# A change to a kernel

A Trainium2 kernel in raw Bass. Each change is traced through the code before it is run; then its result is given, and at the end why.

## The inputs

From the reference program:

~~~python
kernel_name = 'mk_xattn_ffn_d1_seqx_r2_e5b600'
~~~

The reference program's inputs, by name, type and shape:

~~~text
x: float32 [16, 224, 512]
ctx_768: float32 [16, 750, 384]
mask_BxS2_bk0: bool [16, 750]
L0_xattn_W_q: float32 [512, 512]
L0_xattn_W_k: float32 [384, 512]
L0_xattn_W_v: float32 [384, 512]
L0_xattn_W_o: float32 [512, 512]
L0_xattn_b_o: float32 [512]
L0_ffn_Wr: float32 [512, 8]
L0_ffn_W1: float32 [8, 512, 2048]
L0_ffn_W2: float32 [8, 2048, 512]
~~~

## The kernel

This version passes the check below. Parts that the changes do not touch are left out, as marked.

~~~python
from contextlib import ExitStack
import concourse.bass as bass
from concourse import mybir
F32 = mybir.dt.float32
F32R = mybir.dt.float32r
I32 = mybir.dt.int32
U32 = mybir.dt.uint32
U8 = mybir.dt.uint8
ALU = mybir.AluOpType
ACT = mybir.ActivationFunctionType
AX = mybir.AxisListType
B, S, D = 16, 224, 512
SK, DC = 750, 384
H, DH = 8, 64
E, F = 8, 2048
NTOK = B * S
CAP = 1120
R = 112
NT = NTOK // R
KC = 125
NKEY = 2 * KC
DCH, CCH = D // 128, DC // 128
# ... lines 23 to 27 left out
TP = 4
CAPT = (CAP + 127) // 128
# ... lines 30 to 35 stand in the diff
def wait_unless_first(engine, sem, value):
    if not isinstance(value, int) or value > 0:
        engine.wait_ge(sem, value)
def held(engine, passed, sem, value):
    engine.wait_ge(sem, value)
# ... lines 41 to 70 stand in the diff
            pool.wait_ge(cleared, 1)
            pool.affine_select(out=T["ident"][:], in_=T["ident"][:], compare_op=ALU.not_equal, fill=1.0, base=0,
                               pattern=[[-1, 128]], channel_multiplier=1).then_inc(ident_done, 1)
            pool.memset(T["mhalf"][:], -0.5).then_inc(ident_done, 1)
# ... lines 75 to 111 stand in the diff
HITER = sum(k in SPLIT for k, _ in ITER_ORDER)
LAST_ORDER = ITER_ORDER[:8] + ITER_ORDER[16:20] + ITER_ORDER[22:26] + ITER_ORDER[27:]
# ... lines 114 to 141 left out
def attention_short(nc, T, A):
    with ExitStack() as ctx:
        def sb(name, shape, dt=F32):
            return ctx.enter_context(nc.sbuf_tensor(name, shape, dt))
        def psum(name):
            return ctx.enter_context(nc.psum_tensor(name, [128, 512], F32))
        def sem(name):
            return ctx.enter_context(nc.semaphore(name))
        x_sb, c_sb = sb("x_sb", [R, TP, D]), sb("c_sb", [KC, TP, DC])
        m_sb, mb = sb("m_sb", [R, 2, NKEY], U8), sb("mask_bias", [R, 2, NKEY])
        xr = sb("x_res", [R, TP, D])
        xn2 = sb("xn2", [R, TP, D])
        xT = [sb(f"xT_{k}", [128, DCH, TP * R], F32R) for k in ("hi", "lo")]
        cT = [sb(f"cT_{k}", [128, CCH, TP * KC], F32R) for k in ("hi", "lo")]
        qz = [[sb(f"q{h}_{k}", [128, 2, TP * R], F32R) for k in ("hi", "lo")] for h in range(2)]
        kT = [sb(f"k_{k}", [128, 2, TP * KC], F32R) for k in ("hi", "lo")]
        v_sb = [sb(f"v_{k}", [KC, TP, HP, 192], F32R) for k in ("hi", "lo")]
        P = sb("probs", [R, 4, 2, NKEY])
# ... lines 160 to 165 stand in the diff
        st2, mv2, rs2 = sb("st2", [R, TP, 6]), sb("mv2", [R, TP, 2]), sb("rs2", [R, TP])
# ... lines 167 to 174 left out
        st1_done, var1, eps1, rs1_done, xn_done = sem("st1_done"), sem("var1"), sem("eps1"), sem("rs1_done"), sem("xn_done")
# ... lines 176 to 181 stand in the diff
            return v[:, b, :, SK // KC - 2:SK // KC, :].rearrange("o r c d -> (o r) c d")
        def m_row(p, b):
            v = A["mask"].rearrange("(q b) k -> q b k", b=2)[bass.ds(p, 1)]
# ... lines 185 to 189 left out
        def bank(p, nxt, kind, i):
# ... lines 191 to 197 left out
        block = ctx.enter_context(nc.Block())
        @block.sync
        def _(sp):
            def load_front(p):
                sp.dma_start(x_sb[:], rows(A["x"], p)).then_inc(x_in, 16)
                for b in range(2):
                    sp.dma_start(c_sb[:, 2 * b:2 * b + 2, :], c_rows(p, b)).then_inc(c_in, 16)
            def load_mask(p):
                for b in range(2):
                    sp.dma_start(m_sb[:, b, :], m_row(p, b)).then_inc(m_in, 16)
            def iteration(p, nxt):
                sp.dma_start(xr[:], rows(A["x"], p)).then_inc(xr_in, 16)
                if nxt:
                    sp.wait_ge(proj_mm, NPRO if isinstance(p, int) and p == 0 else ring(p - 1, True, "fc", 2) + 1)
                    load_front(p + 1)
                    sp.wait_ge(mbias, p + 1)
                    load_mask(p + 1)
                sp.wait_ge(proj_done, ring(p, nxt, "wo", TP - 1) + 1)
                sp.dma_start(rows(A["out"][0:NTOK, :], p), xr[:]).then_inc(x2_out, 16)
                sp.wait_ge(xn2_done, TP * p + TP)
                sp.dma_start(rows(A["xn2"], p), xn2[:]).then_inc(xn2_out, 16)
                sp.wait_ge(x2_out, 16 * p + 16)
# ... lines 220 to 225 stand in the diff
            iteration(NPAIR - 1, False)
        @block.gpsimd
        def _(pool):
            def rstd(n, var_sem, mv, rs, e_sem, out_sem, cols):
                pool.wait_ge(var_sem, n)
                nc.gpsimd.tensor_tensor(rs, mv, T["eps"][0:R, 0:cols], ALU.add).then_inc(e_sem, 1)
                pool.wait_ge(e_sem, n)
                nc.gpsimd.tensor_tensor(rs, rs, T["mhalf"][0:R, 0:cols], ALU.pow).then_inc(out_sem, 1)
            def front_ln(n):
                rstd(n, var1, mv1[:, :, 1], rs1[:, :], eps1, rs1_done, TP)
            def iteration(p, nxt):
                pool.wait_ge(xr_in, 16 * p + 16)
                for t in range(TP):
                    nc.gpsimd.tensor_tensor(xr[:, t, :], xr[:, t, :], T["bias"][:], ALU.add).then_inc(biased, 1)
                for u in range(NU):
                    pool.wait_ge(recip, NU * p + u + 1)
                    nc.gpsimd.tensor_tensor(P[:, u % 4], P[:, u % 4], rsum[:, u % 4, :].unsqueeze(2).to_broadcast([R, 2, NKEY]),
                                            ALU.mult).then_inc(normed, 1)
                    if nxt and u == TP:
                        front_ln(p + 2)
                for t in range(TP):
                    rstd(TP * p + t + 1, var2, mv2[:, t, 1:2], rs2[:, t:t + 1], eps2, rs2_done, 1)
            front_ln(1)
            iteration(0, True)
            with pool.Fori(1, NPAIR - 1) as p:
                iteration(p, True)
            iteration(NPAIR - 1, False)
        @block.scalar
        def _(act):
            def split_hi(p, nxt, kind, i):
# ... lines 256 to 267 left out
                else:
                    nc.scalar.activation(kT[0][:, i % 2, :], src[:, 0:TP * KC], ACT.Copy).then_inc(proj_hi, 1)
            def iteration(p, nxt):
                for kind, i in split_steps(nxt):
# ... lines 272 to 280 left out
                    elif kind == "t":
                        act.wait_ge(t_mm, NU * p + i + 1)
                        nc.scalar.activation(pT[0][:, i % 2, :], psT[i % 2][0:KC, 0:2 * S], ACT.Copy).then_inc(pt_hi, 1)
                    elif kind == "o" and i % 2:
# ... lines 285 to 294 stand in the diff
            iteration(NPAIR - 1, False)
        @block.vector
        def _(dve):
# ... lines 298 to 331 left out
            def mask_bias(n):
                dve.wait_ge(m_in, 32 * n)
                nc.vector.tensor_scalar(mb[:], m_sb[:], 1.0, BIG, ALU.subtract, ALU.mult).then_inc(mbias, 1)
                dve.wait_ge(mbias, n)
# ... lines 336 to 342 left out
                nc.vector.tensor_tensor(xr[:, t, :], bank(p, nxt, "wo", t)[0:R, :], xr[:, t, :], ALU.add).then_inc(proj_done, 1)
# ... lines 344 to 351 left out
            def iteration(p, nxt):
                for kind, i in steps(nxt):
# ... lines 354 to 393 left out
                    elif kind == "tt":
                        dve.wait_ge(proj_mm, ring(p, nxt, "tt", i) + 1)
                        src = bank(p, nxt, "tt", i)[:, 0:DCH * R].rearrange("p (c r) -> p c r", c=DCH)
                        nc.vector.tensor_copy(x2T[:, :, i * R:(i + 1) * R], src).then_inc(proj_done, 1)
# ... lines 398 to 405 left out
            for h, rows_ in ((0, slice(64, 128)), (1, slice(0, 64))):
                for k in range(2):
# ... lines 408 to 421 stand in the diff
            iteration(NPAIR - 1, False)
        @block.tensor
        def _(pe):
            ident = T["ident"]
            def product(out, stationary, moving, n, first=True, last=True):
                for c in range(n):
                    for j, (a, b) in enumerate(((0, 0), (0, 1), (1, 0))):
                        mm = nc.tensor.matmul(out, stationary(a, c), moving(b, c), start=first and c == 0 and j == 0,
# ... lines 430 to 436 stand in the diff
                at = ring(p, nxt, kind, i)
# ... lines 438 to 443 stand in the diff
                        mm = nc.tensor.transpose(out[:, t * R:(t + 1) * R], x_sb[:, t, i * 128:(i + 1) * 128], ident[0:R, 0:R])
# ... lines 445 to 448 left out
                elif kind == "v":
                    if i == 0:
                        pe.wait_ge(proj_done, ring(p, nxt, "fc", CCH - 1) + 1)
# ... lines 452 to 474 left out
            def iteration(p, nxt):
                for kind, i in steps(nxt):
                    hp, b, h = i // 4, (i // 2) % 2, i % 2
                    if kind == "s":
                        if i == 0:
                            first = isinstance(p, int) and p == 0
# ... lines 481 to 485 left out
                        for it in range(2):
                            at = b * S + it * R
# ... lines 488 to 500 left out
                    elif kind == "o":
# ... lines 502 to 506 left out
                        mm = product(psO[(i // 2) % 2][:, 0:S], lambda k, c: v_sb[k][:, 2 * b + c, hp, h * DH:h * DH + 128],
                                     lambda k, c: pT[k][:, i % 2, c * S:(c + 1) * S], 2, first=h == 0, last=h == 1)
                        if h:
# ... lines 510 to 517 stand in the diff
                iteration(p, True)
# ... lines 519 to 529 left out
def attention_general(nc, T, A):
    with ExitStack() as ctx:
        def sb(name, shape, dt=F32):
            return ctx.enter_context(nc.sbuf_tensor(f"g_{name}", shape, dt))
        def sem(name):
# ... lines 535 to 542 stand in the diff
        qT, kT, v_sb = sb("qT", [DH, 2 * R]), sb("kT", [DH, SK]), sb("v", [KC, NK, D])
        pT, o_sb, oT, x2T = sb("pT", [KC, NK, R]), sb("o", [R, 2, D]), sb("oT", [128, DCH, R]), sb("x2T", [128, DCH, R])
# ... lines 545 to 547 left out
        w_in, x_in, c_in, m_in, xr_in, out_done, xn2_out = (sem("w_in"), sem("x_in"), sem("c_in"), sem("m_in"), sem("xr_in"),
# ... lines 549 to 554 left out
        TAKEN = N - 2
# ... lines 556 to 565 stand in the diff
                sp.dma_start(x_sb[:], rows(A["x"])).then_inc(x_in, 16)
                sp.dma_start(xr[:], rows(A["x"])).then_inc(xr_in, 16)
                sp.dma_start(c_sb[:], A["ctx"].rearrange("q (c r) d -> q r c d", r=KC)[bass.ds(b, 1)]
                             .rearrange("o r c d -> (o r) c d")).then_inc(c_in, 16)
                sp.dma_start(m_sb[:], A["mask"][bass.ds(b, 1), :].partition_broadcast(R)).then_inc(m_in, 16)
                sp.wait_ge(x2_done, 2 * b + 2)
                sp.dma_start(rows(A["out"][0:NTOK, :]), xr[:]).then_inc(out_done, 16)
                sp.wait_ge(xn2_done, 2 * b + 2)
                sp.dma_start(rows(A["xn2"]), xn2[:]).then_inc(xn2_out, 16)
                sp.wait_ge(out_done, 16 * b + 16)
                held(sp, passed, xn2_out, 16 * b + 16)
        @block.gpsimd
        def _(pool):
            def rstd(n, cols, v, r):
                pool.wait_ge(var, n)
                nc.gpsimd.tensor_tensor(r, v, T["eps"][0:R, 0:cols], ALU.add).then_inc(eps, 1)
                pool.wait_ge(eps, n)
                nc.gpsimd.tensor_tensor(r, r, T["mhalf"][0:R, 0:cols], ALU.pow).then_inc(rs_done, 1)
            with pool.Fori(0, B) as b:
                rstd(3 * b + 1, 2, mv[:, :, 1], rs[:, :])
                for it in range(2):
                    rstd(3 * b + it + 2, 1, mv[:, it, 1:2], rs[:, it:it + 1])
        @block.scalar
        def _(act):
            with act.Fori(0, B) as b:
                for i in range(2 * H):
                    act.wait_ge(masked, 2 * H * b + i + 1)
                    nc.scalar.activation(P[:], P[:], ACT.Exp, bias=nmin[:, 2:3], scale=-1.0, accum_out=ssum[:, 0:1]).then_inc(exped, 1)
        @block.vector
        def _(dve):
# ... lines 596 to 669 left out
        def _(pe):
# ... lines 671 to 676 left out
            with pe.Fori(0, B) as b:
                for n, (kind, i, it) in enumerate(ORDER):
# ... lines 679 to 686 left out
                    elif kind == "cT":
                        pe.wait_ge(c_in, 16 * b + 16)
                        for j in range(NK):
                            at = j % (NK // 2) * KC
# ... lines 691 to 703 left out
                    elif kind == "pT":
                        for j in range(NK):
                            at = j % (NK // 2) * R
# ... lines 707 to 720 left out
def each_expert(ap):
    return ap.unsqueeze(1).to_broadcast([R, E, NT])
def each_token(ap):
# ... lines 724 to 730 stand in the diff
        def sem(name):
            return ctx.enter_context(nc.semaphore(name))
        z, probs, rest = sb("z", [R, E, NT]), sb("router_probs", [R, E, NT]), sb("rest", [R, E, NT])
# ... lines 734 to 736 left out
        red, cnt, over = sb("red", [R, 4, NT]), sb("cnt", [R, E]), sb("over", [1, 2])
        more = sb("more_f", [1, E, NBLK])
        ps = ctx.enter_context(nc.psum_tensor("count_ps", [128, 512], F32))
# ... lines 740 to 745 stand in the diff
            nc.gpsimd.iota(id_i[:], pattern=[[R, NT]], base=0, channel_multiplier=1).then_inc(iotas, 1)
            nc.gpsimd.iota(iota_i[:], pattern=[[1, 128]], base=0, channel_multiplier=0).then_inc(iotas, 1)
            nc.gpsimd.iota(iota_t[:], pattern=[[1, CAPT]], base=0, channel_multiplier=0).then_inc(iotas, 1)
            nc.gpsimd.iota(dump_i[:], pattern=[[128, CAPT]], base=NTOK, channel_multiplier=1).then_inc(iotas, 1)
            nc.gpsimd.memset(T["ones_m"][:], 1.0).then_inc(consts, 1)
            nc.gpsimd.memset(T["after"][:], 1.0).then_inc(consts, 1)
            nc.gpsimd.memset(T["not_first"][:], 1.0).then_inc(consts, 1)
            pool.wait_ge(consts, 3)
# ... lines 754 to 759 stand in the diff
            def then(ins):
# ... lines 761 to 772 left out
            nc.vector.tensor_tensor(z[:], logits[:], each_expert(red[:, 0, :]), ALU.subtract).then_inc(shifted, 1)
# ... lines 774 to 803 left out
        @block.scalar
# ... lines 805 to 810 stand in the diff
            pe.wait_ge(step, T["router_steps"] - 3)
            nc.tensor.matmul(ps[0:R, 0:E], T["ones_m"][:], cnt[:], start=True, stop=True).then_inc(counted, 1)
def threshold(nc, T):
    with ExitStack() as ctx:
        def sb(name, shape, dt=F32):
            return ctx.enter_context(nc.sbuf_tensor(name, shape, dt))
        def sem(name):
            return ctx.enter_context(nc.semaphore(name))
        low, cand, bit, add_i = sb("low", [R, E], I32), sb("cand", [R, E], I32), sb("bit", [R, E], I32), sb("add_i", [R, E], I32)
        take, cnt, quota = sb("take", [R, E]), sb("tcnt", [R, E]), sb("quota", [R, E])
        ge, above, tie, before = sb("ge", [R, E, NT]), sb("above", [R, E, NT]), sb("tie", [R, E, NT]), sb("before_t", [R, E, NT])
# ... lines 822 to 824 left out
        SETUP, PER = 2, 7
        block = ctx.enter_context(nc.Block())
        @block.vector
        def _(dve):
# ... lines 829 to 833 left out
            with dve.Fori(0, BITS) as i:
                at = SETUP + PER * i
# ... lines 836 to 860 left out
        def _(pe):
            with pe.Fori(0, BITS + 1) as i:
                pe.wait_ge(part, i + 1)
                nc.tensor.matmul(ps[0:R, 0:E], T["ones_m"][:], cnt[:], start=True, stop=True).then_inc(counted, 1)
            pe.wait_ge(part, BITS + 2)
            nc.tensor.matmul(ps[0:R, 0:E * NT], T["after"][:], flat(tie[:]), start=True, stop=False)
            nc.tensor.matmul(ps[0:R, 0:E * NT], T["ones_m"][:], flat(before[:]), start=False, stop=True).then_inc(ranked, 1)
        @block.gpsimd
        def _(pool):
            pool.wait_ge(step, SETUP + PER * BITS + 9)
        @block.scalar
        def _(act):
            act.wait_ge(step, SETUP + PER * BITS + 9)
# ... lines 874 to 883 stand in the diff
def experts(nc, T, A):
    with ExitStack() as ctx:
        def sb(name, shape, dt=F32):
            return ctx.enter_context(nc.sbuf_tensor(name, shape, dt))
        def psum(name):
# ... lines 889 to 897 stand in the diff
        onehot, moves = sb("onehot", [R, 2, QUART, 128], F32R), sb("moves", [R, NT, CAPT, 4], F32R)
        eq_t, before, pos_i = sb("eq_t", [R, NT, CAPT]), sb("before", [R, E, NT]), sb("pos_i", [R, 2, E, NT], I32)
        slot, gsum = sb("slot", [128, CAPT, 4]), sb("gsum", [128, 3, CAPT])
        gid = [sb(f"gid_{k}", [128, CAPT], I32) for k in ("next", "now")]
# ... lines 902 to 909 stand in the diff
        y_mm, y_done = sem("y_mm"), sem("y_done")
# ... lines 911 to 913 left out
        eq_done, passed, cleared = sem("eq_done"), sem("passed"), sem("y_cleared")
        SLOT_STEPS = 5
        block = ctx.enter_context(nc.Block())
        def cols(k):
            return sum(tile_rows(k, t) for t in range(BLK))
        def refresh(k, f):
            if k == NBLK - 1 and f >= 2:
                return (f - 2) // 2, 2 * (f % 2)
# ... lines 922 to 949 stand in the diff
            def gather(k, ids, sem, value):
                held(pool, passed, sem, value)
                for t in range(BLK):
                    n = tile_rows(k, t)
                    c = TILES[k][t]
                    nc.gpsimd.indirect_dma_start(
                        out=xg[0:n, t, :], out_offset=None, in_=A["xn2"],
                        in_offset=bass.IndirectOffsetOnAxis(ap=ids[0:n, c:c + 1].bitcast(U32), axis=0)).then_inc(gathered, 16)
# ... lines 958 to 965 left out
            def expert(e, nxt):
# ... lines 967 to 970 left out
                if nxt:
                    pool.wait_ge(slots_next, e + 2)
# ... lines 973 to 978 stand in the diff
                expert(e, True)
# ... lines 980 to 988 stand in the diff
                    nc.scalar.activation(xT[0][:, c, 0:cols(k)], psX[c % 2][:, 0:cols(k)], ACT.Copy).then_inc(x_hi, 1)
            def expert(e, nxt):
                for k in range(NBLK):
                    for f in range(FCH):
                        act.wait_ge(h_mm, STEPS * e + FCH * k + f + 1)
                        nc.scalar.activation(hT[0][:, f % 2, 0:cols(k)], psH[f % 2][:, 0:cols(k)], ACT.Relu).then_inc(h_hi, 1)
                        r = refresh(k, f)
# ... lines 996 to 1007 stand in the diff
                expert(e, True)
# ... lines 1009 to 1017 stand in the diff
                    nc.vector.tensor_tensor(xT[1][:, c, 0:cols(k)], psX[c % 2][:, 0:cols(k)], f32(xT[0][:, c, 0:cols(k)]),
                                            ALU.subtract).then_inc(x_lo, 1)
            def slot_moves(e):
                nc.vector.tensor_tensor(eq_t[:], T["iota_t"][:].unsqueeze(1).to_broadcast([R, NT, CAPT]),
                                        T["slot_tile"][:, bass.ds(e, 1), :].rearrange("p o t -> p (o t)").unsqueeze(2)
                                        .to_broadcast([R, NT, CAPT]), ALU.is_equal).then_inc(eq_done, 1)
                dve.wait_ge(eq_done, e + 1)
                nc.vector.tensor_tensor(moves[:], eq_t[:].unsqueeze(3).to_broadcast([R, NT, CAPT, 4]),
                                        T["vals"][:, bass.ds(e, 1), :, :].rearrange("p o t v -> p (o t) v").unsqueeze(2)
                                        .to_broadcast([R, NT, CAPT, 4]), ALU.mult).then_inc(moves_done, 1)
# ... lines 1028 to 1053 left out
            def y_out(e, k):
                dve.wait_ge(y_mm, STEPS * e + FCH * (k + 1))
                dve.wait_ge(slots_now, e + 1)
                wait_unless_first(dve, scattered, 16 * (CAPT * e + BLK * k))
                for t in range(BLK):
                    n, c = tile_rows(k, t), TILES[k][t]
                    nc.vector.tensor_scalar(ys[0:n, t, :], psY[t][0:n, :], gate[1][0:n, c:c + 1], None, ALU.mult).then_inc(y_done, 1)
            def expert(e, nxt):
                for k in range(NBLK):
                    for f in range(FCH):
                        n = cols(k)
                        dve.wait_ge(h_hi, STEPS * e + FCH * k + f + 1)
                        nc.vector.scalar_tensor_tensor(out=hT[1][:, f % 2, 0:n], in0=psH[f % 2][:, 0:n], scalar=0.0,
                                                       in1=f32(hT[0][:, f % 2, 0:n]), op0=ALU.max, op1=ALU.subtract).then_inc(h_lo, 1)
# ... lines 1068 to 1074 stand in the diff
                            if f == 1:
# ... lines 1076 to 1079 left out
                                slot_ids(e + 1)
# ... lines 1081 to 1093 stand in the diff
            dve.wait_ge(prep, 2)
# ... lines 1095 to 1106 left out
            slot_moves(0)
# ... lines 1108 to 1116 stand in the diff
                expert(e, True)
            expert(E - 1, False)
        @block.tensor
        def _(pe):
# ... lines 1121 to 1126 left out
            def turn(n, k, c):
                if c == 0:
                    pe.wait_ge(gathered, 16 * BLK * (n + 1))
                if c >= 2:
                    pe.wait_ge(x_lo, DCH * n + c - 1)
                at = 0
# ... lines 1133 to 1137 left out
            def hidden(e, k, f, n):
# ... lines 1139 to 1145 stand in the diff
                        range(DCH), True, True).then_inc(h_mm, 1)
            def output(e, k, f, tiles):
                pe.wait_ge(h_lo, STEPS * e + FCH * k + f + 1)
                if f == 0:
                    wait_unless_first(pe, y_done, CAPT * e + BLK * k)
# ... lines 1151 to 1180 left out
            def expert(e, nxt):
                for k in range(NBLK):
                    full = nc.values_load(T["more"][0:1, bass.ds(e * NBLK + k, 1)], engines=(mybir.EngineType.PE,), min_val=0,
                                          max_val=1, skip_runtime_bounds_check_because="it is a comparison's result")
                    with pe.If(full == 1):
# ... lines 1186 to 1192 stand in the diff
            for q in range(4):
# ... lines 1194 to 1199 stand in the diff
            expert(E - 1, False)
def persistent(nc, ctx):
    sb = lambda name, shape, dt=F32: ctx.enter_context(nc.sbuf_tensor(name, shape, dt))
# ... lines 1203 to 1206 left out
def routing(nc, ctx):
    sb = lambda name, shape, dt=F32: ctx.enter_context(nc.sbuf_tensor(name, shape, dt))
    return {
        "gate": sb("gate", [R, E, NT]), "has": sb("has", [R, E, NT]), "keep": sb("keep", [R, E, NT]),
        "gate_hi": sb("gate_hi", [R, E, NT], F32R), "vals": sb("vals", [R, E, NT, 4]),
        "slot_tile": sb("slot_tile", [R, E, NT]), "slot_row": sb("slot_row", [R, E, NT]), "not_first": sb("not_first", [R, E, NT]),
        "ones_m": sb("ones_m", [R, R]), "after": sb("after", [R, R]), "iota": sb("iota", [R, 128]),
# ... lines 1214 to 1219 stand in the diff
    A = dict(x=x.rearrange("b s d -> (b s) d"), ctx=ctx, mask=mask.bitcast(U8).rearrange("(b k) -> b k", b=B), wq=wq, wk=wk, wv=wv, wo=wo,
             bo=bo, wr=wr, w1=w1, w2=w2, out=out)
# ... lines 1222 to 1240 stand in the diff
_INS = ["x", "ctx_768", "mask_BxS2_bk0", "L0_xattn_W_q", "L0_xattn_W_k", "L0_xattn_W_v", "L0_xattn_W_o", "L0_xattn_b_o",
# ... lines 1242 to 1259 left out
~~~

## The check

Each version is built for the chip and then run in the instruction-level simulator with its race detector on. The run must end, and the outputs must be finite and agree with the reference within bounds. A version can fail by a data race, a semaphore race, a deadlock, NaN or inf, wrong values, a read of memory that it has not written, or a refusal by the build. The simulator fills memory that was never written with NaN and refuses most reads of bytes that still belong to an earlier tile. The race detector takes semaphore waits and drains, with what follows from them, as order. Queue order serves between TensorE's matmuls and transposes, except in the row-tile case below; on another engine it does not order a compute instruction's write after an earlier compute instruction's read, whatever the distance. It also counts as data races, when nothing orders them, two engines on one PSUM bank and 32-partition quadrant, reads included; two matmuls from different row tiles of one tiling mode into one bank and quadrant; and two Pool instructions in which different Q7 cores both read or both write the same 16 partitions, the cores being counted from each operand's start partition. A wait on an engine's compute instruction covers its earlier compute instructions. Most reads of SBUF or PSUM bytes last written under another tensor's name are refused, padding included.

## Change 1, to the kernel above

~~~diff
--- before.py
+++ after.py
@@ -30,6 +30,7 @@
 BLK = 3
 NBLK = CAPT // BLK
 FCH = F // 128
+ZCOLS = 128
 NDUMP = CAPT * 128
 def f32(ap):
     return ap.bitcast(F32)
@@ -41,30 +42,19 @@
     engine.sem_inc(passed, 1)
 def preamble(nc, T, A):
     with ExitStack() as ctx:
-        stage = ctx.enter_context(nc.sbuf_tensor("w_stage", [128, 14, D], F32))
         mrow = ctx.enter_context(nc.sbuf_tensor("mask_rows", [B, SK], U8))
         m01 = ctx.enter_context(nc.sbuf_tensor("mask_any", [B, 4], F32))
         flag_ps = ctx.enter_context(nc.psum_tensor("flag_ps", [128, 512], F32))
         sem = lambda n: ctx.enter_context(nc.semaphore(n))
-        w_in, b_in, mask_in, zero_out = sem("w_in"), sem("b_in"), sem("mask_in"), sem("zero_out")
-        hi_done, lo_done, cleared, ident_done = sem("hi_done"), sem("lo_done"), sem("cleared"), sem("ident_done")
-        flag_step, flag_sum, zeroed = sem("flag_step"), sem("flag_sum"), sem("zeroed")
-        parts = [("wq", A["wq"], DCH), ("wk", A["wk"], CCH), ("wv", A["wv"], CCH), ("wo", A["wo"], DCH)]
+        b_in, mask_in, cleared, ident_done = sem("b_in"), sem("mask_in"), sem("cleared"), sem("ident_done")
+        flag_step, flag_sum, filled = sem("flag_step"), sem("flag_sum"), sem("filled")
         block = ctx.enter_context(nc.Block())
         @block.sync
         def _(sp):
             sp.dma_start(mrow[:], A["mask"]).then_inc(mask_in, 16)
-            at = 0
-            for name, w, n in parts:
-                sp.dma_start(stage[:, at:at + n, :], w.rearrange("(c p) n -> p c n", p=128)).then_inc(w_in, 16)
-                at += n
             sp.dma_start(T["bias"][:], A["bo"].rearrange("(a n) -> a n", a=1).partition_broadcast(R)).then_inc(b_in, 16)
             sp.dma_start(T["wr"][:], A["wr"].rearrange("(c p) n -> p c n", p=128)).then_inc(b_in, 16)
-            sp.wait_ge(zeroed, 1)
-            for a in range(CAPT):
-                sp.dma_start(A["out"][NTOK + a * 128:NTOK + (a + 1) * 128, :], T["zrow"][:]).then_inc(zero_out, 16)
             sp.wait_ge(b_in, 32)
-            sp.wait_ge(zero_out, 16 * CAPT)
         @block.gpsimd
         def _(pool):
             pool.memset(T["ident"][:], 0.0).then_inc(cleared, 1)
@@ -75,37 +65,37 @@
             pool.memset(T["eps"][:], EPS).then_inc(ident_done, 1)
         @block.vector
         def _(dve):
-            nc.vector.memset(T["zrow"][:], 0.0).then_inc(zeroed, 1)
-            nc.vector.memset(T["ones"][:], 1.0).then_inc(zeroed, 1)
+            nc.vector.memset(T["zrow"][:], 0.0).then_inc(filled, 1)
+            nc.vector.memset(T["ones"][:], 1.0).then_inc(filled, 1)
             dve.wait_ge(mask_in, 16)
             nc.vector.tensor_reduce(m01[:, 0:1], mrow[:, 0:SK - NKEY], AX.X, ALU.max).then_inc(flag_step, 1)
             nc.vector.tensor_reduce(m01[:, 1:2], mrow[:, SK - NKEY:SK], AX.X, ALU.max).then_inc(flag_step, 1)
             dve.wait_ge(flag_step, 2)
             nc.vector.tensor_tensor(m01[:, 2:3], m01[:, 0:1], m01[:, 1:2], ALU.is_lt).then_inc(flag_step, 1)
-            for c in range(14):
-                dve.wait_ge(hi_done, c + 1)
-                dst = T["w_lo"][:, c, :]
-                nc.vector.tensor_tensor(dst, stage[:, c, :], f32(T["w_hi"][:, c, :]), ALU.subtract).then_inc(lo_done, 1)
             dve.wait_ge(flag_sum, 1)
             nc.vector.tensor_scalar(m01[0:1, 3:4], flag_ps[0:1, 0:1], float(B) - 0.5, None, ALU.is_gt).then_inc(flag_step, 1)
             dve.wait_ge(flag_step, 4)
             nc.vector.tensor_copy(T["flag"][:], m01[0:1, 3:4]).then_inc(flag_step, 1)
             dve.wait_ge(flag_step, 5)
-        @block.scalar
-        def _(act):
-            for c in range(14):
-                act.wait_ge(w_in, 16 * 4)
-                nc.scalar.activation(T["w_hi"][:, c, :], stage[:, c, :], ACT.Copy).then_inc(hi_done, 1)
         @block.tensor
         def _(pe):
             pe.wait_ge(flag_step, 3)
-            pe.wait_ge(zeroed, 2)
+            pe.wait_ge(filled, 2)
             nc.tensor.matmul(flag_ps[0:1, 0:1], m01[:, 2:3], T["ones"][0:B, 0:1], start=True, stop=True).then_inc(flag_sum, 1)
+def clear_dump_rows(sp, T, A):
+    for a in range(CAPT):
+        sp.dma_start(A["out"][NTOK + a * 128:NTOK + (a + 1) * 128, :].rearrange("r (a n) -> r a n", n=ZCOLS),
+                     T["zrow"][:].unsqueeze(1).to_broadcast([128, D // ZCOLS, ZCOLS])).then_inc(T["dump_cleared"], 16)
+PARTS = {"wv": (0, CCH), "wq": (CCH, DCH), "wk": (CCH + DCH, CCH), "wo": (2 * CCH + DCH, DCH)}
+WCH = 2 * (CCH + DCH)
+def chunks_before(name):
+    return PARTS[name][0] + PARTS[name][1]
 PRO_ORDER = [("fx", 0), ("fx", 1), ("fx", 2), ("fx", 3), ("fc", 0), ("fc", 1), ("fc", 2), ("v", 0), ("v", 1), ("q", 0), ("k", 0)]
 ITER_ORDER = [("v", 2), ("v", 3), ("q", 1), ("k", 1), ("q", 2), ("k", 2), ("q", 3), ("k", 3),
               ("fx", 0), ("fx", 1), ("fx", 2), ("fx", 3), ("fc", 0), ("fc", 1), ("fc", 2), ("v", 0),
               ("wo", 0), ("wo", 1), ("wo", 2), ("wo", 3), ("v", 1), ("q", 0),
               ("tt", 0), ("tt", 1), ("tt", 2), ("tt", 3), ("k", 0), ("lg", 0)]
+SPLIT_AT = {("v", 0): "wv", ("v", 1): "wq", ("q", 0): "wk"}
 NPRO, NITER = len(PRO_ORDER), len(ITER_ORDER)
 SPLIT = ("fx", "fc", "v", "q", "k")
 HPRO = NPRO
@@ -160,6 +150,10 @@
         pT = [sb(f"pT_{k}", [KC, 2, 2 * S], F32R) for k in ("hi", "lo")]
         oT = [sb(f"oT_{k}", [128, HP, TP * R], F32R) for k in ("hi", "lo")]
         x2T = sb("x2T", [128, DCH, TP * R])
+        w_raw = sb("w_raw", [128, 2, D])
+        idle = x2T[:].rearrange("p c r -> p (c r)")
+        ring_slots = [w_raw[:, 0, :], w_raw[:, 1, :]] + [idle[:, i * D:(i + 1) * D] for i in range(DCH * TP * R // D)]
+        NS = len(ring_slots)
         lgT = sb("lgT", [E, TP * R])
         nmax, ssum, rsum = sb("nmax", [R, 4, 2]), sb("ssum", [R, 4, 2]), sb("rsum", [R, 4, 2])
         st1, mv1, rs1 = sb("st1", [R, TP, 6]), sb("mv1", [R, TP, 2]), sb("rs1", [R, TP])
@@ -176,6 +170,7 @@
         st2_done, var2, eps2, rs2_done, xn2_done = sem("st2_done"), sem("var2"), sem("eps2"), sem("rs2_done"), sem("xn2_done")
         biased, lg_copied, lg_t, mbias, zeros = sem("biased"), sem("lg_copied"), sem("lg_t"), sem("mbias"), sem("zeros")
         passed = sem("passed")
+        w_in, w_hi, w_lo = [sem(f"w_in{i}") for i in range(NS)], sem("w_hi_done"), sem("w_lo_done")
         rows = lambda ap, p, t=TP: ap.rearrange("(q t r) d -> q r t d", t=t, r=R)[bass.ds(p, 1)].rearrange("o r t d -> (o r) t d")
         def c_rows(p, b):
             v = A["ctx"].rearrange("(q b) (c r) d -> q b r c d", b=2, r=KC)[bass.ds(p, 1)]
@@ -220,6 +215,12 @@
                 held(sp, passed, xn2_out, 16 * p + 16)
             load_front(0)
             load_mask(0)
+            for name, (at, n) in PARTS.items():
+                for c in range(at, at + n):
+                    if c >= NS:
+                        sp.wait_ge(w_lo, c - NS + 1)
+                    sp.dma_start(ring_slots[c % NS], A[name][(c - at) * 128:(c - at + 1) * 128, :]).then_inc(w_in[c % NS], 16)
+            clear_dump_rows(sp, T, A)
             iteration(0, True)
             with sp.Fori(1, NPAIR - 1) as p:
                 iteration(p, True)
@@ -285,10 +286,18 @@
                         j, hp, b = i // 2, i // 4, (i // 2) % 2
                         act.wait_ge(o_mm, NU // 2 * p + j + 1)
                         nc.scalar.activation(oT[0][:, hp, b * S:(b + 1) * S], psO[j % 2][:, 0:S], ACT.Copy).then_inc(o_hi, 1)
+            def split_weight(name):
+                at, n = PARTS[name]
+                for c in range(at, at + n):
+                    act.wait_ge(w_in[c % NS], 16 * (c // NS + 1))
+                    nc.scalar.activation(T["w_hi"][:, c, :], ring_slots[c % NS], ACT.Copy).then_inc(w_hi, 1)
             for kind, i in PRO_ORDER:
+                if (kind, i) in SPLIT_AT:
+                    split_weight(SPLIT_AT[kind, i])
                 if kind == "v" and i == 0:
                     act.wait_ge(zeros, 4)
                 split_hi(None, True, kind, i)
+            split_weight("wo")
             iteration(0, True)
             with act.Fori(1, NPAIR - 1) as p:
                 iteration(p, True)
@@ -408,14 +417,23 @@
                     s = nc.vector.memset(f32(qz[h][k][rows_, :, :]), 0.0).then_inc(zeros, 1)
             for k in range(2):
                 nc.vector.memset(f32(v_sb[k][:, :, :, 64:128]), 0.0).then_inc(zeros, 1)
-            mask_bias(1)
             for t in range(TP):
                 front_stats(1, t)
             front_aggr(1)
             for t in range(TP):
                 front_apply(1, t)
+            mask_bias(1)
+            def split_weight(name):
+                at, n = PARTS[name]
+                for c in range(at, at + n):
+                    dve.wait_ge(w_hi, c + 1)
+                    nc.vector.tensor_tensor(T["w_lo"][:, c, :], ring_slots[c % NS], f32(T["w_hi"][:, c, :]),
+                                            ALU.subtract).then_inc(w_lo, 1)
             for kind, i in PRO_ORDER:
+                if (kind, i) in SPLIT_AT:
+                    split_weight(SPLIT_AT[kind, i])
                 split_lo(None, True, kind, i)
+            split_weight("wo")
             iteration(0, True)
             with dve.Fori(1, NPAIR - 1) as p:
                 iteration(p, True)
@@ -430,7 +448,7 @@
                                               stop=last and c == n - 1 and j == 2, skip_group_check=True)
                 return mm
             def w(name):
-                at, n = {"wq": (0, DCH), "wk": (4, CCH), "wv": (7, CCH), "wo": (10, DCH)}[name]
+                at, n = PARTS[name]
                 return [T["w_hi"][:, at:at + n, :], T["w_lo"][:, at:at + n, :]]
             wq, wk, wv, wo = w("wq"), w("wk"), w("wv"), w("wo")
             def proj(p, nxt, kind, i, n):
@@ -438,6 +456,10 @@
                 out = bank(p, nxt, kind, i)
                 if p is not None or at >= 2:
                     pe.wait_ge(proj_done, at - 1)
+                if p is None and (kind, i) in (("v", 0), ("q", 0), ("k", 0)):
+                    pe.wait_ge(w_lo, chunks_before("w" + kind))
+                if isinstance(p, int) and p == 0 and (kind, i) == ("wo", 0):
+                    pe.wait_ge(w_lo, WCH)
                 if kind == "fx":
                     pe.wait_ge(xn_done, n)
                     for t in range(TP):
@@ -510,8 +532,9 @@
                             mm.then_inc(o_mm, 1)
                     else:
                         proj(p, nxt, kind, i, p + 2)
-            pe.wait_ge(zeros, 6)
             for kind, i in PRO_ORDER:
+                if kind == "v" and i == 0:
+                    pe.wait_ge(zeros, 6)
                 proj(None, True, kind, i, 1)
             iteration(0, True)
             with pe.Fori(1, NPAIR - 1) as p:
@@ -535,8 +558,8 @@
             return ctx.enter_context(nc.semaphore(f"g_{name}"))
         NK, HALF = SK // KC, SK // 2
         ORDER = general_order()
-        w = sb("w", [128, 14, D])
-        wq, wk, wv, wo = w[:, 0:4, :], w[:, 4:7, :], w[:, 7:10, :], w[:, 10:14, :]
+        w = sb("w", [128, WCH, D])
+        wq, wk, wv, wo = (w[:, PARTS[name][0]:chunks_before(name), :] for name in ("wq", "wk", "wv", "wo"))
         x_sb, xr, xn2, c_sb = sb("x", [R, 2, D]), sb("xr", [R, 2, D]), sb("xn2", [R, 2, D]), sb("c", [KC, NK, DC])
         m_sb, mb, P = sb("m", [R, SK], U8), sb("mask_bias", [R, SK]), sb("probs", [R, SK])
         xT, cT = sb("xT", [128, DCH, 2 * R]), sb("cT", [128, CCH, SK])
@@ -556,10 +579,9 @@
         block = ctx.enter_context(nc.Block())
         @block.sync
         def _(sp):
-            at = 0
-            for name, n in (("wq", DCH), ("wk", CCH), ("wv", CCH), ("wo", DCH)):
+            for name, (at, n) in PARTS.items():
                 sp.dma_start(w[:, at:at + n, :], A[name].rearrange("(c p) n -> p c n", p=128)).then_inc(w_in, 16)
-                at += n
+            clear_dump_rows(sp, T, A)
             with sp.Fori(0, B) as b:
                 rows = lambda ap: ap.rearrange("(q t r) d -> q r t d", t=2, r=R)[bass.ds(b, 1)].rearrange("o r t d -> (o r) t d")
                 sp.wait_ge(taken, 1 + TAKEN * b)
@@ -724,7 +746,33 @@
     return ap.unsqueeze(2).to_broadcast([R, E, NT])
 def flat(ap):
     return ap.rearrange("p e t -> p (e t)")
-def router(nc, T):
+STEPS = NBLK * FCH
+PIECES = 4
+WPAIRS = FCH // 2
+QUART = NT // 4
+EARLY = 2
+EARLY_LO = 1
+POOL_PAIRS = 4
+def piece(T, k, pair, j):
+    if j < 2:
+        return T["w1"][k][:, 2 * j:2 * j + 2, pair * 256:(pair + 1) * 256]
+    return T["w2"][k][:, 2 * pair + j - 2, :]
+def staged(T, pair, j):
+    s = T["stage"][:, pair % 2, j, :]
+    return s.rearrange("p (c f) -> p c f", c=2) if j < 2 else s
+def load_pair(sp, T, A, e, pair):
+    w = A["w1"][bass.ds(e, 1)].rearrange("o (c p) f -> p (o c) f", p=128)
+    sp.dma_start(T["stage"][:, pair % 2, 0:2, :].rearrange("p j (c f) -> p (j c) f", c=2),
+                 w[:, :, pair * 256:(pair + 1) * 256]).then_inc(T["w_in"][pair % 2], 16)
+    w = A["w2"][bass.ds(e, 1)].rearrange("o (c p) n -> p (o c) n", p=128)
+    sp.dma_start(T["stage"][:, pair % 2, 2:4, :], w[:, 2 * pair:2 * pair + 2, :]).then_inc(T["w_in"][pair % 2], 16)
+def split_pair_hi(act, nc, T, e, pair, j):
+    act.wait_ge(T["w_in"][pair % 2], 32 * (WPAIRS // 2 * e + pair // 2 + 1))
+    nc.scalar.activation(piece(T, 0, pair, j), staged(T, pair, j), ACT.Copy).then_inc(T["w_hi_done"], 1)
+def split_pair_lo(engine, T, e, pair, j):
+    engine.wait_ge(T["w_hi_done"], PIECES * (WPAIRS * e + pair) + j + 1)
+    engine.tensor_tensor(piece(T, 1, pair, j), staged(T, pair, j), f32(piece(T, 0, pair, j)), ALU.subtract).then_inc(T["w_lo_done"], 1)
+def router(nc, T, A):
     with ExitStack() as ctx:
         def sb(name, shape, dt=F32):
             return ctx.enter_context(nc.sbuf_tensor(name, shape, dt))
@@ -740,6 +788,11 @@
         iotas, consts, step, shifted, exped, counted = (sem("iotas"), sem("consts"), sem("step"), sem("shifted"),
                                                         sem("exped"), sem("counted"))
         block = ctx.enter_context(nc.Block())
+        @block.sync
+        def _(sp):
+            for pair in range(EARLY):
+                load_pair(sp, T, A, 0, pair)
+            sp.wait_ge(T["dump_cleared"], 16 * CAPT)
         @block.gpsimd
         def _(pool):
             nc.gpsimd.iota(rank_i[:], pattern=[[-1, E], [0, NT]], base=E, channel_multiplier=0).then_inc(iotas, 1)
@@ -754,6 +807,9 @@
             nc.gpsimd.affine_select(out=T["after"][:], in_=T["after"][:], compare_op=ALU.is_gt, fill=0.0, base=0,
                                     pattern=[[1, R]], channel_multiplier=-1).then_inc(consts, 1)
             nc.gpsimd.memset(T["not_first"][:, :, 0:1], 0.0).then_inc(consts, 1)
+            for pair in range(EARLY_LO):
+                for j in range(PIECES):
+                    split_pair_lo(nc.gpsimd, T, 0, pair, j)
         @block.vector
         def _(dve):
             done = [0]
@@ -805,6 +861,9 @@
         def _(act):
             act.wait_ge(shifted, 1)
             nc.scalar.activation(z[:], z[:], ACT.Exp).then_inc(exped, 1)
+            for pair in range(EARLY):
+                for j in range(PIECES):
+                    split_pair_hi(act, nc, T, 0, pair, j)
         @block.tensor
         def _(pe):
             pe.wait_ge(consts, 5)
@@ -874,10 +933,6 @@
         @block.sync
         def _(sp):
             sp.wait_ge(step, SETUP + PER * BITS + 9)
-STEPS = NBLK * FCH
-PIECES = 4
-WPAIRS = FCH // 2
-QUART = NT // 4
 TILES = ((0, 1, 8), (2, 3, 7), (4, 5, 6))
 def tile_rows(k, t):
     return min(128, CAP - TILES[k][t] * 128)
@@ -889,9 +944,7 @@
             return ctx.enter_context(nc.psum_tensor(name, [128, 512], F32))
         def sem(name):
             return ctx.enter_context(nc.semaphore(name))
-        w1 = [sb(f"w1_{k}", [128, DCH, F], F32R) for k in ("hi", "lo")]
-        w2 = [sb(f"w2_{k}", [128, FCH, D], F32R) for k in ("hi", "lo")]
-        stage = sb("stage", [128, 2, PIECES, 512])
+        w1, w2 = T["w1"], T["w2"]
         xg, xT = sb("xg", [128, BLK, D]), [sb(f"xgT_{k}", [128, DCH, BLK * 128], F32R) for k in ("hi", "lo")]
         hT = [sb(f"hT_{k}", [128, 2, BLK * 128], F32R) for k in ("hi", "lo")]
         ys = sb("ys", [128, BLK, D])
@@ -902,8 +955,6 @@
         sid = [sb(f"sid_{k}", [128, CAPT], I32) for k in ("next", "now")]
         gate = [sb(f"slot_gate_{k}", [128, CAPT]) for k in ("next", "now")]
         psY, psH, psX, psI = [psum(f"psY{i}") for i in range(BLK)], [psum("psH0"), psum("psH1")], [psum("psX0"), psum("psX1")], psum("psI")
-        w_in = [sem("w_in0"), sem("w_in1")]
-        w_hi, w_lo = sem("w_split_hi"), sem("w_split_lo")
         gathered, scattered = sem("gathered"), sem("scattered")
         x_mm, x_hi, x_lo = sem("x_mm"), sem("x_hi"), sem("x_lo")
         h_mm, h_hi, h_lo = sem("h_mm"), sem("h_hi"), sem("h_lo")
@@ -922,28 +973,16 @@
             if k == 0 and f < 2:
                 return WPAIRS - 1, 2 * f
             return None
-        def piece(k, pair, j):
-            if j < 2:
-                return w1[k][:, 2 * j:2 * j + 2, pair * 256:(pair + 1) * 256]
-            return w2[k][:, 2 * pair + j - 2, :]
-        def staged(pair, j):
-            s = stage[:, pair % 2, j, :]
-            return s.rearrange("p (c f) -> p c f", c=2) if j < 2 else s
         @block.sync
         def _(sp):
-            def load(e, pair, first):
-                if not first:
-                    sp.wait_ge(w_lo, PIECES * (WPAIRS * e + pair - 1))
-                w = A["w1"][bass.ds(e, 1)].rearrange("o (c p) f -> p (o c) f", p=128)
-                sp.dma_start(stage[:, pair % 2, 0:2, :].rearrange("p j (c f) -> p (j c) f", c=2),
-                             w[:, :, pair * 256:(pair + 1) * 256]).then_inc(w_in[pair % 2], 16)
-                w = A["w2"][bass.ds(e, 1)].rearrange("o (c p) n -> p (o c) n", p=128)
-                sp.dma_start(stage[:, pair % 2, 2:4, :], w[:, 2 * pair:2 * pair + 2, :]).then_inc(w_in[pair % 2], 16)
-            for pair in range(WPAIRS):
-                load(0, pair, pair < 2)
+            def load(e, pair):
+                sp.wait_ge(T["w_lo_done"], PIECES * (WPAIRS * e + pair - 1))
+                load_pair(sp, T, A, e, pair)
+            for pair in range(EARLY, WPAIRS):
+                load(0, pair)
             with sp.Fori(1, E) as e:
                 for pair in range(WPAIRS):
-                    load(e, pair, False)
+                    load(e, pair)
             sp.wait_ge(scattered, 16 * CAPT * E)
         @block.gpsimd
         def _(pool):
@@ -973,6 +1012,9 @@
                     gather(0, gid[0], x_mm, DCH * (NBLK * e + 3))
                 scatter(e, 1)
                 scatter(e, 2)
+            for pair in range(EARLY_LO, POOL_PAIRS):
+                for j in range(PIECES):
+                    split_pair_lo(nc.gpsimd, T, 0, pair, j)
             gather(0, gid[0], slots_next, 1)
             expert(0, True)
             with pool.Fori(1, E - 1) as e:
@@ -980,9 +1022,6 @@
             expert(E - 1, False)
         @block.scalar
         def _(act):
-            def split_w(e, pair, j):
-                act.wait_ge(w_in[pair % 2], 32 * (WPAIRS // 2 * e + pair // 2 + 1))
-                nc.scalar.activation(piece(0, pair, j), staged(pair, j), ACT.Copy).then_inc(w_hi, 1)
             def split_x(n, k):
                 for c in range(DCH):
                     act.wait_ge(x_mm, DCH * n + c + 1)
@@ -996,12 +1035,12 @@
                         if r and (k == 0 or nxt):
                             wait_unless_first(act, y_mm, STEPS * e if k == 0 else STEPS * e + FCH * k + 2 * r[0] + 2)
                             for j in (r[1], r[1] + 1):
-                                split_w(e if k == 0 else e + 1, r[0], j)
+                                split_pair_hi(act, nc, T, e if k == 0 else e + 1, r[0], j)
                     if k < NBLK - 1 or nxt:
                         split_x(NBLK * e + k + 1, (k + 1) % NBLK)
-            for pair in range(WPAIRS - 1):
+            for pair in range(EARLY, WPAIRS - 1):
                 for j in range(PIECES):
-                    split_w(0, pair, j)
+                    split_pair_hi(act, nc, T, 0, pair, j)
             split_x(0, 0)
             expert(0, True)
             with act.Fori(1, E - 1) as e:
@@ -1009,9 +1048,6 @@
             expert(E - 1, False)
         @block.vector
         def _(dve):
-            def split_w(e, pair, j):
-                dve.wait_ge(w_hi, PIECES * (WPAIRS * e + pair) + j + 1)
-                nc.vector.tensor_tensor(piece(1, pair, j), staged(pair, j), f32(piece(0, pair, j)), ALU.subtract).then_inc(w_lo, 1)
             def split_x(n, k):
                 for c in range(DCH):
                     dve.wait_ge(x_hi, DCH * n + c + 1)
@@ -1068,7 +1104,7 @@
                         r = refresh(k, f)
                         if r and (k == 0 or nxt):
                             for j in (r[1], r[1] + 1):
-                                split_w(e if k == 0 else e + 1, r[0], j)
+                                split_pair_lo(nc.vector, T, e if k == 0 else e + 1, r[0], j)
                         if k == 0 and f == 8:
                             slots_take_over(e)
                         if k == 1 and nxt:
@@ -1081,13 +1117,13 @@
                     if k < NBLK - 1 or nxt:
                         split_x(NBLK * e + k + 1, (k + 1) % NBLK)
                     y_out(e, k)
-            for bank in (*psH, psY[BLK - 1]):
-                s = nc.vector.memset(bank[:], 0.0)
-            s.then_inc(cleared, 1)
             nc.vector.tensor_tensor_scan(flat(before[:]), flat(T["not_first"][:]), flat(T["keep"][:]), 0.0,
                                          ALU.mult, ALU.add).then_inc(prep, 1)
             dve.wait_ge(prep, 1)
             nc.vector.tensor_tensor(before[:], before[:], T["keep"][:], ALU.subtract).then_inc(marks, 1)
+            for bank in (*psH, psY[BLK - 1]):
+                s = nc.vector.memset(bank[:], 0.0)
+            s.then_inc(cleared, 1)
             dve.wait_ge(placed, 1)
             pos = psI[0:R, 0:E * NT].rearrange("p (e t) -> p e t", e=E)
             nc.vector.tensor_copy(pos_i[:, 0], pos).then_inc(prep, 1)
@@ -1108,9 +1144,10 @@
             for q in range(4):
                 slot_onehot(0, q)
             slot_ids(0)
-            for pair in range(WPAIRS - 1):
+            dve.wait_ge(T["w_lo_done"], PIECES * POOL_PAIRS)
+            for pair in range(POOL_PAIRS, WPAIRS - 1):
                 for j in range(PIECES):
-                    split_w(0, pair, j)
+                    split_pair_lo(nc.vector, T, 0, pair, j)
             split_x(0, 0)
             expert(0, True)
             with dve.Fori(1, E - 1) as e:
@@ -1139,7 +1176,7 @@
                 if f == 0:
                     pe.wait_ge(x_lo, DCH * (NBLK * e + k + 1))
                 if k == 0 and f % 2 == 0:
-                    pe.wait_ge(w_lo, PIECES * (WPAIRS * e + f // 2 + 1))
+                    pe.wait_ge(T["w_lo_done"], PIECES * (WPAIRS * e + f // 2 + 1))
                 if f >= 2 or k > 0:
                     pe.wait_ge(h_lo, STEPS * e + FCH * k + f - 1)
                 product(psH[f % 2][:, 0:n], lambda a, c: w1[a][:, c, f * 128:(f + 1) * 128], lambda b, c: xT[b][:, c, 0:n],
@@ -1186,7 +1223,6 @@
                         expert_block(e, k, nxt, BLK)
                     with pe.Else():
                         expert_block(e, k, nxt, BLK - 1)
-            pe.wait_ge(cleared, 1)
             pe.wait_ge(marks, 1)
             nc.tensor.matmul(psI[0:R, 0:E * NT], T["after"][:], flat(T["keep"][:]), start=True, stop=False)
             nc.tensor.matmul(psI[0:R, 0:E * NT], T["ones_m"][:], flat(before[:]), start=False, stop=True).then_inc(placed, 1)
@@ -1194,6 +1230,7 @@
                 slot_product(0, q)
             for c in range(DCH):
                 turn(0, 0, c)
+            pe.wait_ge(cleared, 1)
             expert(0, True)
             with pe.Fori(1, E - 1) as e:
                 expert(e, True)
@@ -1214,6 +1251,12 @@
         "iota_t": sb("iota_t", [R, CAPT]), "dump": sb("dump", [128, CAPT]),
         "more": sb("more", [1, E * NBLK], I32),
     }
+def expert_weights(nc, T, ctx):
+    T["w1"] = [ctx.enter_context(nc.sbuf_tensor(f"w1_{k}", [128, DCH, F], F32R)) for k in ("hi", "lo")]
+    T["w2"] = [ctx.enter_context(nc.sbuf_tensor(f"w2_{k}", [128, FCH, D], F32R)) for k in ("hi", "lo")]
+    T["stage"] = ctx.enter_context(nc.sbuf_tensor("stage", [128, 2, PIECES, 512], F32))
+    T["w_in"] = [ctx.enter_context(nc.semaphore(f"w_in{i}")) for i in range(2)]
+    T["w_hi_done"], T["w_lo_done"] = (ctx.enter_context(nc.semaphore(f"w_split_{k}")) for k in ("hi", "lo"))
 def flag_value(nc, T):
     return nc.values_load(T["flag"][0:1, 0:1], min_val=0, max_val=1, skip_runtime_bounds_check_because="it is a comparison's result")
 def build(nc, x, ctx, mask, wq, wk, wv, wo, bo, wr, w1, w2, out):
@@ -1222,19 +1265,20 @@
     A["xn2"] = nc.dram_tensor("xn2_rows", [NTOK, D], F32, kind="Internal").ap()
     with ExitStack() as stack:
         T = persistent(nc, stack)
+        T["dump_cleared"] = stack.enter_context(nc.semaphore("dump_cleared"))
         with ExitStack() as att:
             sb = lambda name, shape, dt=F32: att.enter_context(nc.sbuf_tensor(name, shape, dt))
-            T["w_hi"], T["w_lo"] = sb("w_hi", [128, 14, D], F32R), sb("w_lo", [128, 14, D], F32R)
+            T["w_hi"], T["w_lo"] = sb("w_hi", [128, WCH, D], F32R), sb("w_lo", [128, WCH, D], F32R)
             T["bias"], T["wr"] = sb("bias", [R, D]), sb("wr", [128, DCH, E])
-            with nc.sbuf_tensor("zrow", [128, D], F32) as z:
-                T["zrow"] = z
-                preamble(nc, T, A)
+            T["zrow"] = sb("zrow", [128, ZCOLS])
+            preamble(nc, T, A)
             with nc.If(flag_value(nc, T) == 1):
                 attention_short(nc, T, A)
             with nc.Else():
                 attention_general(nc, T, A)
         T |= routing(nc, stack)
-        router(nc, T)
+        expert_weights(nc, T, stack)
+        router(nc, T, A)
         with nc.If(flag_value(nc, T) == 1):
             threshold(nc, T)
         experts(nc, T, A)
~~~

### Trace

1. Hunks in order.
   - `ZCOLS = 128`.
   - The preamble loses `stage`, the weight loads and splits, the dump-row stores and the ACT block.
   - New `clear_dump_rows`, `PARTS`, `WCH`, `SPLIT_AT`.
   - `attention_short`: `w_raw`, five `ring_slots` (three inside `x2T`), `w_in[5]`, `w_hi`, `w_lo`; SP loads, ACT and DVE splits, PE waits. `mask_bias(1)` and `zeros` 6 move.
   - `attention_general`: new weight order and dump stores.
   - `router` loads pairs 0 and 1 early. ACT splits both, Pool makes pair 0's low part, SP waits `dump_cleared`.
   - `experts`: weights come from `T`; Pool does pairs 1 to 3, DVE 4 to 6. `cleared` moves.
   - `expert_weights` is allocated before the router; `zrow` is held through attention.

2. The ring. `PARTS` gives wv 0-2, wq 3-6, wk 7-9, wo 10-13, so WCH = 14. `x2T` holds 4*448 = 1792 floats, so three slots of 512 and NS = 5. SP for c=5 waits `w_lo` 1, for c=13 waits 9. ACT waits `w_in[c % NS]` at 16, then 32 at c=5, 48 at c=10. Can a slot be overwritten while ACT reads it? DVE's low split waits `w_hi` c+1 and SP waits that `w_lo`, so both readers are done. Each slot has its own semaphore, and its next DMA follows ACT's wait through `w_lo`.

3. Does the ring deadlock? ACT and DVE both split wv before v0, wq before v1, wk before q0, and wo after the prologue. Chunk 13 needs `w_lo` 9, reached inside the wk split. That split follows `split_lo` of v1, which needs PE's v1, which needs only wv. SP issues `load_front(0)` and `load_mask(0)` before the ring, and nothing in the prologue needs the later `xr` load. No cycle.

4. PE reads of weights. v0 waits `w_lo` 3, q0 7, k0 10, and `wo` 0 in iteration 0 waits 14. DVE waits `w_hi` before each low part, so the high part is covered too. `proj` runs with p=None in the prologue and the integer 0 in the first iteration, so both conditions fire. Later trips follow on the same engine.

5. `x2T` then gets `nc.vector.tensor_copy(x2T[...])` at `tt`. Queue order on VectorE does not protect the earlier read of a ring slot. DVE waits `proj_mm` for `tt`, and that PE product follows `pe.wait_ge(w_lo, WCH)`. So every ring read precedes the overwrite. The name is `x2T` throughout.

6. Moved waits. `zeros` 6 on PE now stands before v0; fx and fc are transposes of x and c and read neither `qz` nor `v_sb`. `mask_bias(1)` still precedes iteration 0, and SP waits `mbias` before the next mask load.

7. Space in attention, bytes per partition. x_sb 8192, c_sb 6144, m_sb 500, mb 2000, xr and xn2 16384, xT 14336, cT 12000, qz 14336, kT 8000, v_sb 24576 with HP=4, P 8000, pT 7168, oT 14336, x2T 7168, lgT 1792, w_raw 4096: 149028. Statistics add about 384. Weights 57344, bias 2048, wr 128, zrow 512 make 60032. Together 209444. Persistent names such as `ident` (512) and logits (probably 1024) bring it near 211000. The Trainium skill's SBUF page leaves about 208 KiB, 212992. The printed lines fit, by about 2 KB; the remaining persistent tensors are left out.

8. `zrow` is read by nine DMAs whose completion is awaited only at the end of the router's SP program, while attention's scope has already closed. Can a router write hit those bytes? `zrow` sits 57344+2048+128 = 59520 past the persistent tensors. Routing takes 11264 for the token tensors and about 1576 more, 12840. `w1_hi` then spans 12840 to 45608 and `w1_lo` 45608 to 78376. So `zrow` lies in `w1_lo` at offset 13912 to 14424: chunk 1, columns about 1430 to 1558, pairs 5 and 6.

9. The router writes `w1_lo` only for pair 0, columns 0 to 255. ACT's high parts go to `w1_hi` and `w2_hi`; `stage` and router temporaries lie higher. Alignment padding cannot move 1430 to below 256. Pairs 5 and 6 are written in `experts`, after the router block whose SP waited 16*9 = 144. The dump rows of `out` are likewise scattered to only then. Block ends do order engines: the preamble's `ident` is used later with no wait on `ident_done`. The overlap closes.

10. `zrow` is filled in the preamble before its block ends. The store's source is [128, 4 with step 0, 128], the destination [128,4,128]: equal shapes, and a repeating source is legal in a DMA.

11. Weight pairs. `load_pair` gives 32 per pair on `w_in[pair % 2]`; ACT waits the full 32, or 64 for pair 2. SP in `experts` loads pair 2 after `w_lo_done` 4, pair 3 after 8, pair 6 after 20, pair 7 after 24. Pool supplies up to 16 and DVE from there. Could Pool and DVE increments meet one wait in either order? `dve.wait_ge(T["w_lo_done"], PIECES * POOL_PAIRS)` puts all 16 Pool increments before DVE's first.

12. Deadlock among these: Pool's pairs 1 to 3 need ACT's high parts, which for pairs 2 and 3 need loads gated by Pool's own earlier pairs. DVE's slot work before its wait needs PE's `placed` and slot products, not the gather. Pool then gathers on `slots_next` 1. ACT's pair 6 needs DVE's pair 4, whose load needs only Pool's 12. It drains.

13. Pool operands: `stage`, `w1` and `w2` are all SBUF, no PSUM, with 128 partitions from 0, so every core stays on its own 16. The fp32 subtraction into F32R is the operation DVE performed; two inputs are legal on GpSimd.

14. `cleared`: DVE clears `psH` and `psY[2]` after `marks`, while PE works in `psI` and `psX`. The body of `slot_product` is left out; it also serves mid-expert, when `psH` and `psY` are in use. PE waits `cleared` before `expert(0)`, the first shown user of these banks.

15. Forecast: no printed line yields a fault. The riskiest new access is the late DMA read of `zrow`, closed by its address in pairs 5 and 6 together with `sp.wait_ge(T["dump_cleared"], 16 * CAPT)`. The tight attention space is the remaining doubt.

Verdict before the run: it passes the check (chance of passing: 77 in 100).

### Result

The version passed the check.

## Why change 1 passed

A near version was refused by the build:

~~~text
AssertionError: ran out of SBUF while allocating tensor oT_hi (dt.float32r[128, 4, 448]); need 7168B, have 768B (base=228576, top=229344)
  line 1296, in kernel: build(nc, *args, out)
  line 1271, in build: attention_short(nc, T, A)
  line 152, in attention_short: oT = [sb(f"oT_{k}", [128, HP, TP * R], F32R) for k in ("hi", "lo")]
  line 135, in sb: return ctx.enter_context(nc.sbuf_tensor(name, shape, dt))
~~~

From that version to this one:

~~~diff
--- before.py
+++ after.py
@@ -138,5 +138,4 @@
         def sem(name):
             return ctx.enter_context(nc.semaphore(name))
-        w_raw = sb("w_raw", [128, WCH, D])
         x_sb, c_sb = sb("x_sb", [R, TP, D]), sb("c_sb", [KC, TP, DC])
         m_sb, mb = sb("m_sb", [R, 2, NKEY], U8), sb("mask_bias", [R, 2, NKEY])
@@ -152,4 +151,8 @@
         oT = [sb(f"oT_{k}", [128, HP, TP * R], F32R) for k in ("hi", "lo")]
         x2T = sb("x2T", [128, DCH, TP * R])
+        w_raw = sb("w_raw", [128, 2, D])
+        idle = x2T[:].rearrange("p c r -> p (c r)")
+        ring_slots = [w_raw[:, 0, :], w_raw[:, 1, :]] + [idle[:, i * D:(i + 1) * D] for i in range(DCH * TP * R // D)]
+        NS = len(ring_slots)
         lgT = sb("lgT", [E, TP * R])
         nmax, ssum, rsum = sb("nmax", [R, 4, 2]), sb("ssum", [R, 4, 2]), sb("rsum", [R, 4, 2])
@@ -168,5 +171,5 @@
         biased, lg_copied, lg_t, mbias, zeros = sem("biased"), sem("lg_copied"), sem("lg_t"), sem("mbias"), sem("zeros")
         passed = sem("passed")
-        w_in, w_hi, w_lo = {n: sem(f"{n}_in") for n in PARTS}, sem("w_hi_done"), sem("w_lo_done")
+        w_in, w_hi, w_lo = [sem(f"w_in{i}") for i in range(NS)], sem("w_hi_done"), sem("w_lo_done")
         rows = lambda ap, p, t=TP: ap.rearrange("(q t r) d -> q r t d", t=t, r=R)[bass.ds(p, 1)].rearrange("o r t d -> (o r) t d")
         def c_rows(p, b):
@@ -212,8 +215,10 @@
                 held(sp, passed, xn2_out, 16 * p + 16)
             load_front(0)
+            load_mask(0)
             for name, (at, n) in PARTS.items():
-                sp.dma_start(w_raw[:, at:at + n, :], A[name].rearrange("(c p) n -> p c n", p=128)).then_inc(w_in[name], 16)
-                if name == "wv":
-                    load_mask(0)
+                for c in range(at, at + n):
+                    if c >= NS:
+                        sp.wait_ge(w_lo, c - NS + 1)
+                    sp.dma_start(ring_slots[c % NS], A[name][(c - at) * 128:(c - at + 1) * 128, :]).then_inc(w_in[c % NS], 16)
             clear_dump_rows(sp, T, A)
             iteration(0, True)
@@ -284,7 +289,7 @@
             def split_weight(name):
                 at, n = PARTS[name]
-                act.wait_ge(w_in[name], 16)
                 for c in range(at, at + n):
-                    nc.scalar.activation(T["w_hi"][:, c, :], w_raw[:, c, :], ACT.Copy).then_inc(w_hi, 1)
+                    act.wait_ge(w_in[c % NS], 16 * (c // NS + 1))
+                    nc.scalar.activation(T["w_hi"][:, c, :], ring_slots[c % NS], ACT.Copy).then_inc(w_hi, 1)
             for kind, i in PRO_ORDER:
                 if (kind, i) in SPLIT_AT:
@@ -423,5 +428,5 @@
                 for c in range(at, at + n):
                     dve.wait_ge(w_hi, c + 1)
-                    nc.vector.tensor_tensor(T["w_lo"][:, c, :], w_raw[:, c, :], f32(T["w_hi"][:, c, :]),
+                    nc.vector.tensor_tensor(T["w_lo"][:, c, :], ring_slots[c % NS], f32(T["w_hi"][:, c, :]),
                                             ALU.subtract).then_inc(w_lo, 1)
             for kind, i in PRO_ORDER:
~~~

The tightest place is SBUF in `attention_short`. The code gives the sizes; the message gives the limit, `top=229344`.

In the near version `w_raw` is `[128, WCH, D]`, 14*512*4 = 28672 bytes. It stands first, so `oT_hi` finds `base=228576` and 768 bytes where it needs 7168.

Here that tensor is gone: 228576 - 28672 = 199904 before `oT`. Then `oT` takes 14336, `x2T` 7168, the new `w_raw = sb("w_raw", [128, 2, D])` 4096, `lgT` 1792 and the printed statistics 384, making 227680. At most 1664 bytes remain, less padding and any tensor in the left-out lines.

The saving comes from `ring_slots`: two slots in `w_raw` and three in `x2T`, which is idle until `tt`. Reuse adds order that must hold. `sp.wait_ge(w_lo, c - NS + 1)` keeps a new DMA off a slot until DVE has read it, and DVE's `w_hi` wait puts ACT's read before that. Each slot's own `w_in` shows when its data has landed. `pe.wait_ge(w_lo, WCH)` precedes `wo`, and DVE waits on `proj_mm` before `x2T` is written at `tt`. Leaving out any of these waits: not run.

On a chip. No chip run of this version is shown, and a pass in the simulator leaves that open.

The trace in hindsight. The forecast was right. Step 7 decided the space and steps 2 to 5 the slot reuse; none of the fifteen is false. Step 7's 149028 and 209444 recount. Its use of HP=4 rested on a left-out line, and the message's `dt.float32r[128, 4, 448]` settles it. Its persistent sizes were partly guessed; the message's base, less the printed tensors and a 16 KiB reserve taken to lie below it, leaves 1852 bytes for them and any padding. Its 212992 plus 16384 is 229376, 32 above the printed top. The doubt about space is settled by the pass. Step 14 noted that `slot_product` is left out, and step 9 inferred that block ends order engines; the pass agrees with both in the simulator only.

To carry over. When a staging buffer moves into a scope that is already nearly full, add up that scope in bytes. Where it is cut to slots in a tensor idle until later, find the waits that put every slot read before the slot's next load and before that tensor's own first write.
